# A change to a kernel

A Trainium2 kernel in raw Bass for eight cores. Each change is traced through the code before it is run; then its result is given, and at the end why.

## The inputs

From the reference program:

~~~python
kernel_name = 'mk_macaron_d1_jaxref_1024_eda2f7'
def setup_inputs(seed: int = 0):
    np.random.seed(seed)
    _w = jnp.asarray
    def _L0_attn_setup():
        import jax, jax.numpy as jnp
        import numpy as np
        from jax import lax
        D_MODEL = 1024
        N_HEADS = 8
        D_HEAD = 64
        D_INNER = N_HEADS * D_HEAD
        B, T = (4, 4096)
        LN_EPS = 1e-05
        NORM_EPS = 1e-12
        key = jax.random.key(seed)
        ks = jax.random.split(key, 6)
        s_proj = (2.0 / (D_MODEL + D_INNER)) ** 0.5
        x = jax.random.normal(ks[0], (B, T, D_MODEL), jnp.float32)
        Wq = jax.random.normal(ks[1], (D_MODEL, D_INNER), jnp.float32) * s_proj
        Wk = jax.random.normal(ks[2], (D_MODEL, D_INNER), jnp.float32) * s_proj
        Wv = jax.random.normal(ks[3], (D_MODEL, D_INNER), jnp.float32) * s_proj
        Wa = jax.random.normal(ks[4], (D_MODEL, D_INNER), jnp.float32) * s_proj
        ba = jnp.full((D_INNER,), 3.0, jnp.float32)
        Wo = jax.random.normal(ks[5], (D_INNER, D_MODEL), jnp.float32) * s_proj
        gamma = jnp.ones((D_MODEL,), jnp.float32)
        beta = jnp.zeros((D_MODEL,), jnp.float32)
        return {'x': x, 'Wq': Wq, 'Wk': Wk, 'Wv': Wv, 'Wa': Wa, 'ba': ba, 'Wo': Wo, 'gamma': gamma, 'beta': beta}
    _L0_attn_in = _L0_attn_setup()
    def _L0_ffn_setup():
        import jax, jax.numpy as jnp
        import numpy as np
        BS, L, D = (4, 2048, 1024)
        H, E, K = (8, 16, 2)
        HD = D // H
        I = 4096 // H
        key = jax.random.key(seed)
        ks = jax.random.split(key, 10)
        s = lambda k, shp, fan: jax.random.normal(k, shp, jnp.float32) / np.sqrt(fan)
        return {'x': jax.random.normal(ks[0], (BS, L, D), jnp.float32), 'Wm': s(ks[1], (D, D), D), 'bm': jnp.zeros((D,), jnp.float32), 'expert_emb': jax.random.normal(ks[2], (HD, E), jnp.float32), 'W1': s(ks[3], (E, HD, I), HD), 'b1': jnp.zeros((E, I), jnp.float32), 'W2': s(ks[4], (E, I, HD), I), 'b2': jnp.zeros((E, HD), jnp.float32), 'Wo': s(ks[5], (D, D), D), 'bo': jnp.zeros((D,), jnp.float32)}
    _L0_ffn_in = _L0_ffn_setup()
    _d = {
        "L0_attn_x": _L0_attn_in["x"],
        "L0_attn_Wq": _L0_attn_in["Wq"],
        "L0_attn_Wk": _L0_attn_in["Wk"],
        "L0_attn_Wv": _L0_attn_in["Wv"],
        "L0_attn_Wa": _L0_attn_in["Wa"],
        "L0_attn_ba": _L0_attn_in["ba"],
        "L0_attn_Wo": _L0_attn_in["Wo"],
        "L0_attn_gamma": _L0_attn_in["gamma"],
        "L0_attn_beta": _L0_attn_in["beta"],
        "L0_ffn_Wm": _L0_ffn_in["Wm"],
        "L0_ffn_bm": _L0_ffn_in["bm"],
        "L0_ffn_expert_emb": _L0_ffn_in["expert_emb"],
        "L0_ffn_W1": _L0_ffn_in["W1"],
        "L0_ffn_b1": _L0_ffn_in["b1"],
        "L0_ffn_W2": _L0_ffn_in["W2"],
        "L0_ffn_b2": _L0_ffn_in["b2"],
        "L0_ffn_Wo": _L0_ffn_in["Wo"],
        "L0_ffn_bo": _L0_ffn_in["bo"],
    }
    _x0 = _d["L0_attn_x"]
    _d["L0_attn_x"] = jax.random.normal(jax.random.fold_in(jax.random.key(seed), 1), (8, 4096, 1024), dtype=_x0.dtype)
    del _x0
    return _d
~~~

## The kernel

This version passes the check below. Parts that the changes do not touch are left out, as marked.

~~~python
import numpy as np
import ml_dtypes
from contextlib import ExitStack
import concourse.bass as bass
import concourse.mybir as mybir
from concourse.bass_utils import run_bass_kernel_spmd
F32 = mybir.dt.float32
BF16 = mybir.dt.bfloat16
I32 = mybir.dt.int32
AF = mybir.ActivationFunctionType
ALU = mybir.AluOpType
AX = mybir.AxisListType
D = 1024
T = 4096
NE = 16
H = 8
DI = 512
NB = 32
BPC = 4
NCH = NB // BPC
BS = 256
SUB = BPC * 128 * H
NX = (2 * SUB) // BS + NE - 1
NGRP = (NX + 3) // 4
LN_EPS = 1e-5
NORM_EPS_SQ = 1e-24
class Waiter:
    def __init__(self, eng):
        self.eng = eng
        self.seen = {}
    def wait_ge(self, sem, value):
        if value > 0 and self.seen.get(id(sem), 0) < value:
            self.eng.wait_ge(sem, value)
            self.seen[id(sem)] = value
class Ring:
    def __init__(self, slots):
        self.slots = slots
        self.count = 0
        self.slot = {}
        self.last = [None] * slots
    def take(self, key):
        i = self.count % self.slots
        before, self.last[i] = self.last[i], key
        self.slot[key] = i
        self.count += 1
        return i, before
PACK = 6
NWORD = (NX + PACK - 1) // PACK
class ExpertAddress:
    def __init__(self, eng, name, words, i, shift, size):
        self.eng = eng
        self.reg = eng.alloc_register(name)
        down = 4 * (i % PACK) - shift
        eng.reg_alu(self.reg, words[i // PACK], abs(down),
                    ALU.logical_shift_right if down >= 0 else ALU.logical_shift_left)
        eng.reg_alu(self.reg, self.reg, (NE - 1) << shift, ALU.bitwise_and)
        self.value = bass.RuntimeValue.of_register_unchecked(self.reg).with_bounds(
            min_val=0, max_val=(NE - 1) << shift)
        self.names = {eng.lower_val(self.value * size).name}
    def at(self, table, width):
        return table[:, bass.ds(self.value, width)]
    def used(self, instr):
        for a in instr.ins.ins:
            if isinstance(a, mybir.RegisterAccessPattern):
                self.names.add(a.regref)
        return instr
    def free(self):
        for n in sorted(self.names):
            self.eng.free_register(bass.RegisterHandle(n, self.eng.engine))
        self.eng.free_register(self.reg)
SEMS = """c_in w_wm w_w1 w_w2 w_wo w_t zx
xl0 xl1 xl2 xl3 xc0 xc1 xs0 xs1
xg0 xg1 xg2 xg3 yg0 yg1 yg2 sc0 sc1
ga0 ga1 ga2 ga3
p_wt p_we p_lb p_at p_h p_l p_rt p_rr p_et p_w1 p_y p_ct p_wo
a_xnT a_ex a_g a_cT
v_ini v_wt v_we v_st v_ln v_xn v_h v_r v_mb v_rt v_pos v_et v_xT v_y v_cm v_cb v_xo v_d v_dl w_rst w_rs2
tl0 tl1 tl2 tl3 tc0 tc1 ts0 ts1
q_tx q_z q_k q_n q_q q_v q_kt q_at q_o q_u q_wo
b_xT b_e b_sp b_sq b_kev b_nl b_eq b_ek b_sc b_v b_kT b_oT
u_ini u_ve u_rr u_ln b_r a_ln v_ve u_xn u_p u_pm u_n2 u_pk u_qt u_kt u_at u_sd u_uu u_su u_s2 u_x2
g_xr""".split()
def build_program():
    nc = bass.Bass("TRN2", target_bir_lowering=False)
    def din(name, shape, dt=F32):
        return nc.dram_tensor(name, shape, dt, kind="ExternalInput").ap()
    d_x = din("xin", [128, NB, D])
    d_wm = din("wm", [128, 8, D])
    d_wo = din("wo", [128, 8, D])
    d_w1 = din("w1", [4, 128, NE * 128])
    d_w2 = din("w2", [4, 128, NE * 128])
    d_emb = din("emb", [128, NE])
    d_b1 = din("b1", [128, 4, NE])
    d_b2 = din("b2", [1, NE * 128])
    d_bm = din("bm", [1, D])
    d_bmc = din("bmc", [128, H])
    d_bo = din("bo", [1, D])
    d_wq = din("wq", [128, 8, DI])
    d_wk = din("wk", [128, 8, DI])
    d_wv = din("wv", [128, 8, DI])
    d_wa = din("wa", [128, 8, DI])
    d_woa = din("woa", [128, 4, D])
    d_ba = din("ba", [128, 4])
    d_gamma = din("gamma", [128, 8])
    d_beta = din("beta", [128, 8])
    d_ident = din("ident", [128, 128], BF16)
    d_tri = din("tri", [128, 128], BF16)
    d_ones = din("ones", [128, 128], BF16)
    d_hmat = din("hmat", [128, 128], BF16)
    d_hilo = din("hilo", [2, 2])
    d_ce = din("ce", [128, NE])
    d_jv = din("jv", [128, 16])
    d_iob = din("iob", [1, 2, NWORD * PACK])
    d_rst = din("rst", [128, 512], BF16)
    d_rst128 = din("rst128", [128, 512], BF16)
    d_mask2 = din("mask2", [128, 2, 64], BF16)
    d_out = nc.dram_tensor("xo", [128, NB, D], F32, kind="ExternalOutput").ap()
    x1_d = nc.dram_tensor("x1_d", [128, NB, D], BF16).ap()
    x2_d = nc.dram_tensor("x2_d", [128, NB, D], BF16).ap()
    xd = [nc.dram_tensor(f"xd{i}", [NX * BS, 128], BF16).ap() for i in range(2)]
    yd = [nc.dram_tensor(f"yd{i}", [NX * BS, 128], BF16).ap() for i in range(3)]
    with ExitStack() as root:
        E = root.enter_context
        def sb(name, shape, dt):
            return E(nc.sbuf_tensor(name, shape, dt))
# ... lines 126 to 147 left out
        with ExitStack() as fs:
            F = fs.enter_context
            def fsb(name, shape, dt):
                return F(nc.sbuf_tensor(name, shape, dt))
# ... lines 152 to 156 left out
            xnT = fsb("xnT", [128, 8, 512], BF16)
            hs = [fsb(f"hs{i}", [128, BPC, D], BF16) for i in range(2)]
            xt = [fsb(f"xt{i}", [128, 4, 256], BF16) for i in range(4)]
            xT = [fsb(f"xT{i}", [128, 256], BF16) for i in range(3)]
# ... lines 161 to 181 left out
            ps_tp = F(nc.psum_tensor("ps_tp", [128, 2, 1024], BF16))
            ps_acc = F(nc.psum_tensor("ps_acc", [128, 2, 1024], F32))
            ps_y = F(nc.psum_tensor("ps_y", [128, 2, 512], F32))
# ... lines 185 to 191 left out
        with ExitStack() as asx:
            A = asx.enter_context
            def asb(name, shape, dt):
                return A(nc.sbuf_tensor(name, shape, dt))
# ... lines 196 to 213 left out
            vb = [asb(f"vb{i}", [128, 4, 512], BF16) for i in range(2)]
            kT = [asb(f"kT{i}", [128, 4, 128], BF16) for i in range(2)]
            at = [asb(f"at{i}", [128, 8, 128], BF16) for i in range(2)]
            oT = [asb(f"oT{i}", [128, 4, 128], BF16) for i in range(2)]
            st32 = asb("st32", [128, 4, 128], F32)
            stb = [asb(f"stb{i}", [128, 4, 128], BF16) for i in range(2)]
            su = asb("su", [128, 4, 64], F32)
            xr = [asb(f"xr{i}", [128, D], F32) for i in range(2)]
            x2s = [asb(f"x2s{i}", [128, D], BF16) for i in range(2)]
            tst = asb("tst", [128, 4, 2, 6], F32)
            tmv = asb("tmv", [128, 4, 2], F32)
            tr = asb("tr", [128, 6, 4], F32)
            rr = [asb(f"rr{i}", [128, 2, 4], F32) for i in range(3)]
            npm = [asb(f"npm{i}", [128, 4, 4], F32) for i in range(2)]
            dpe = [asb(f"dpe{i}", [128, 4, 4], F32) for i in range(2)]
            ee = [asb(f"ee{i}", [128, 3, 4, 4], F32) for i in range(2)]
            pj = A(nc.psum_tensor("pj", [128, 3, 512], F32))
            ps_t = A(nc.psum_tensor("ps_t", [128, 1024], BF16))
            ps_a = A(nc.psum_tensor("ps_a", [128, 2, 2, 4, 64], F32))
            ps_o = A(nc.psum_tensor("ps_o", [128, 4, 128], F32))
            ps_u = A(nc.psum_tensor("ps_u", [128, 4, 128], F32))
        s = {n: E(nc.semaphore(n + "_sem")) for n in SEMS}
        block = E(nc.Block())
        r_tp, r_acc, r_y, r_pj, r_t = Ring(2), Ring(2), Ring(2), Ring(3), Ring(1)
        def given_back(key):
            kind, n, i = key
            return {"WT": ("v_wt", n + 1), "WE": ("v_we", n + 1),
                    "AT": ("a_xnT", 4 * n + i + 1), "CT": ("a_cT", 4 * n + i + 1),
                    "ET": ("v_xT", NX * n + i + 1),
                    "H": ("v_h", 4 * n + i + 1), "W1": ("a_g", 4 * (NX * n + i) + 4),
                    "WO": ("v_xo", 4 * n + i + 1),
                    "L": ("v_st", n + 1), "RT": ("v_rt", n + 1), "RR": ("v_pos", n + 1),
                    "Y": ("v_y", NX * n + i + 1),
                    "TZ": ("b_e", 4 * n + i + 1), "TK": ("b_kev", 4 * n + i + 1),
                    "TN": ("u_n2", 4 * n + i + 1), "TQ": ("u_qt", 4 * n + i + 1),
                    "TV": ("b_v", 4 * n + i + 1), "TX": ("b_xT", 8 * n + 2 * i + 2),
                    "KT": ("b_kT", 4 * n + i + 1), "TO": ("u_x2", 8 * n + i + 1)}[kind]
        def steps(f):
            for t in range(-3, NCH + 2):
                yield [8 * f + c if 0 <= c < NCH else None for c in (t + 3, t + 2, t, t - 2)]
        LN_I = (2, 4, 6, 8)
        XN_I = (24, 25, 26, 27)
        AT_I = (0, 2, 4, 6)
        L_I, R_I, RT_I, RR_I = 8, 9, 16, 19
        CB_I = (23, 28, 33, 38)
        CT_I = (26, 31, 36, 41)
        CW_I = (28, 33, 38, 43)
        XO_I = (29, 34, 39, 44)
        XS_I = (30, 35, 40, 45)
        def ffn_done(W, f):
            W.wait_ge(s["v_xo"], 4 * NCH * (f + 1))
            W.wait_ge(s["xs0"], 16 * 2 * NCH * (f + 1))
            W.wait_ge(s["xs1"], 16 * 2 * NCH * (f + 1))
        def attention_done(W):
            W.wait_ge(s["u_x2"], 8 * NCH)
            W.wait_ge(s["ts0"], 16 * 2 * NCH)
            W.wait_ge(s["ts1"], 16 * 2 * NCH)
        @block.sync
        def _(e):
            W = Waiter(e)
            def load_experts(n, g):
                q = NGRP * n + g
                nb = min(4, NX - 4 * g)
                W.wait_ge(s["p_we"], 9)
                if q >= 4:
                    n0, g0 = divmod(q - 4, NGRP)
                    W.wait_ge(s["p_et"], NX * n0 + min(4 * g0 + 4, NX))
                W.wait_ge(s[f"sc{n % 2}"], 16 * 64 * (n // 2 + 1))
                e.dma_start(out=xt[q % 4][:, 0:nb, :],
                            in_=xd[n % 2][1024 * g:1024 * g + BS * nb, :].rearrange(
                                "(b p j) c -> p b (j c)", p=128, j=2)).then_inc(s[f"xg{q % 4}"], 16)
            def store_experts(n, g):
                q = NGRP * n + g
                nb = min(4, NX - 4 * g)
                W.wait_ge(s["v_y"], NX * n + min(4 * g + 4, NX))
                W.wait_ge(s["v_cb"], 4 * (n - 2))
                e.dma_start(out=yd[n % 3][1024 * g:1024 * g + BS * nb, :].rearrange(
                                "(b p j) c -> p b (j c)", p=128, j=2),
                            in_=ys[q % 3][:, 0:nb, :]).then_inc(s[f"yg{q % 3}"], 16)
            def ffn(f):
                half = [t[:].bitcast(BF16)[:, 0:D] for t in (xa if f else [])]
                xcv = [t[:].bitcast(BF16)[:, 0:D] if f else t[:] for t in xc]
                xov = [t[:] if f else t[:].bitcast(BF16)[:, 0:D] for t in xo]
                src = x2_d if f else d_x
                dst = d_out if f else x1_d
                e.dma_start(out=rst[:], in_=d_rst).then_inc(s["w_rst"], 16)
                e.dma_start(out=bmB[:], in_=d_bm.broadcast_to([128, D])).then_inc(s["w_rst"], 16)
                def load_blocks(n):
                    W.wait_ge(s["v_xn"], 4 * n)
                    for b in range(BPC):
                        e.dma_start(out=half[b] if f else xa[b][:],
                                    in_=src[:, 4 * (n % NCH) + b, :]).then_inc(s[f"xl{b}"], 16)
                load_blocks(NCH * f)
                for ln, a, ex, cb in steps(f):
                    if ex is not None:
                        load_experts(ex, 0)
                        load_experts(ex, 1)
                    for i in range(NX):
                        if ex is not None and i % 4 == 0:
                            if i // 4 + 2 < NGRP:
                                load_experts(ex, i // 4 + 2)
                            if i >= 4:
                                store_experts(ex, i // 4 - 1)
                        if ln is not None and i == 30 and (ln + 1) % NCH:
                            load_blocks(ln + 1)
                        if cb is not None and i in XS_I:
                            b = XS_I.index(i)
                            u = 4 * cb + b
                            W.wait_ge(s["v_xo"], u + 1)
                            e.dma_start(out=dst[:, 4 * (cb % NCH) + b, :],
                                        in_=xov[u % 2]).then_inc(s[f"xs{u % 2}"], 16)
                        if cb is not None:
                            for b in ((0, 1) if i == 12 else (2,) if i == XS_I[0] else (3,) if i == XS_I[1] else ()):
                                u = 4 * cb + b
                                W.wait_ge(s["v_xo"], u - 1)
                                W.wait_ge(s["v_ini"], 16)
                                e.dma_start(out=xcv[u % 2],
                                            in_=src[:, 4 * (cb % NCH) + b, :]).then_inc(s[f"xc{u % 2}"], 16)
                    if ex is not None:
                        store_experts(ex, NGRP - 1)
                W.wait_ge(s["xs0"], 16 * 2 * NCH * (f + 1))
                W.wait_ge(s["xs1"], 16 * 2 * NCH * (f + 1))
            def attention():
                ffn_done(W, 0)
                e.dma_start(out=rst128[:], in_=d_rst128).then_inc(s["w_rs2"], 16)
                for c in range(-3, NCH + 1):
                    for b in range(4):
                        if c + 3 < NCH and b == 2:
                            W.wait_ge(s["u_xn"], 4 * (c + 3))
                            for j in range(4):
                                e.dma_start(out=tx[j][:], in_=x1_d[:, 4 * (c + 3) + j, :]).then_inc(s[f"tl{j}"], 16)
                        if 0 <= c < NCH:
                            u = 4 * c + b
                            W.wait_ge(s["g_xr"], u - 1)
                            e.dma_start(out=txc[u % 2][:], in_=x1_d[:, u, :]).then_inc(s[f"tc{u % 2}"], 16)
                        u = 4 * c + b - 1
                        if 0 <= u < NB:
                            W.wait_ge(s["u_x2"], 2 * u + 2)
                            e.dma_start(out=x2_d[:, u, :], in_=x2s[u % 2][:]).then_inc(s[f"ts{u % 2}"], 16)
                W.wait_ge(s["ts0"], 16 * 2 * NCH)
                W.wait_ge(s["ts1"], 16 * 2 * NCH)
            for dst, src in [
                    (ident[:], d_ident), (tri[:], d_tri), (ones[:], d_ones), (hmat[:], d_hmat),
                    *((b1c[m][:], d_b1[:, m, :]) for m in range(4)), (hilo[:], d_hilo),
                    (ce[:], d_ce), (jv[:], d_jv), (iob[:], d_iob), (gam[:], d_gamma), (bet[:], d_beta),
                    (ba_raw[:], d_ba), (mask2[:], d_mask2),
                    (xo[0][0:2, :], d_b2[0:1, 0:D].broadcast_to([2, D])),
                    (xo[1][0:2, :], d_b2[0:1, D:2 * D].broadcast_to([2, D])),
                    (xc[0][0:2, :], d_bo.broadcast_to([2, D])), (xc[1][:, 0:H], d_bmc)]:
                e.dma_start(out=dst, in_=src).then_inc(s["c_in"], 16)
            ffn(0)
            attention()
            ffn(1)
        @block.gpsimd
        def _(e):
            W = Waiter(e)
            def scatter(n):
                W.wait_ge(s["zx"], 16 * 12)
                W.wait_ge(s["v_d"], n + 1)
                W.wait_ge(s["v_h"], 4 * n + 4)
                W.wait_ge(s["v_xT"], NX * (n - 1))
                for b in range(BPC):
                    for h in range(H):
                        for k in range(2):
                            e.indirect_dma_start(
                                out=xd[n % 2],
                                out_offset=bass.IndirectOffsetOnAxis(
                                    ap=pos[n % 5][:, k, 8 * b + h:8 * b + h + 1], axis=0),
                                in_=hs[n % 2][:, b, 128 * h:128 * (h + 1)],
                                in_offset=None).then_inc(s[f"sc{n % 2}"], 16)
            def gather(n):
                for j in range(3):
                    W.wait_ge(s[f"yg{j}"], 16 * (NGRP // 3) * (n + 1))
                for b in range(BPC):
                    u = 4 * n + b
                    W.wait_ge(s["v_cb"], u - 3)
                    for h in range(H):
                        for k in range(2):
                            e.indirect_dma_start(
                                out=gt[u % 4][:, h, k, :], out_offset=None, in_=yd[n % 3],
                                in_offset=bass.IndirectOffsetOnAxis(
                                    ap=pos[n % 5][:, k, 8 * b + h:8 * b + h + 1],
                                    axis=0)).then_inc(s[f"ga{u % 4}"], 16)
            def ffn(f):
                n0 = NCH * f
                for t in range(-1, NCH + 1):
                    if t + 1 < NCH:
                        scatter(n0 + t + 1)
                    if t >= 1:
                        gather(n0 + t - 1)
            e.dma_start(out=wm[:], in_=d_wm).then_inc(s["w_wm"], 16)
            e.dma_start(out=emb[:], in_=d_emb).then_inc(s["w_wm"], 16)
            for m in range(4):
                e.dma_start(out=w1[m][:], in_=d_w1[m]).then_inc(s["w_w1"], 16)
            for k in range(4):
                e.dma_start(out=w2[k][:], in_=d_w2[k]).then_inc(s["w_w2"], 16)
            e.dma_start(out=wo[:], in_=d_wo).then_inc(s["w_wo"], 16)
            ffn(0)
            ffn_done(W, 0)
            for dst, src in [(wa, d_wa), (wk, d_wk), (wq, d_wq), (wv, d_wv), (woa, d_woa)]:
                e.dma_start(out=dst[:], in_=src).then_inc(s["w_t"], 16)
            for u in range(NB):
                c, b = divmod(u, 4)
                W.wait_ge(s[f"tc{u % 2}"], 16 * (u // 2 + 1))
                W.wait_ge(s["u_rr"], 2 * (c + 1))
                W.wait_ge(s["u_x2"], 2 * (u - 1))
                e.tensor_scalar(out=xr[u % 2][:], in0=txc[u % 2][:], scalar1=rr[c % 3][:, 0, b:b + 1],
                                scalar2=rr[c % 3][:, 1, b:b + 1], op0=ALU.mult,
                                op1=ALU.add).then_inc(s["g_xr"], 1)
            attention_done(W)
            e.dma_start(out=wo[:], in_=d_wo).then_inc(s["w_wo"], 16)
            ffn(1)
        @block.tensor
        def _(e):
            W = Waiter(e)
            where = {}
            words = [e.alloc_register(f"pe_word{i}") for i in range(NWORD)]
            def mm(out, lhsT, rhs, start, stop):
                return e.matmul(out, lhsT, rhs, start=start, stop=stop, skip_group_check=True)
            def take(ring, key):
                slot, before = ring.take(key)
                if before is not None:
                    name, count = given_back(before)
                    W.wait_ge(s[name], count)
                return slot
            def we_transposes(k):
                p = take(r_tp, ("WT", k, 0))
                for h in range(H):
                    i = e.transpose(ps_tp[:, p, 128 * h:128 * (h + 1)], wm[:, k, 128 * h:128 * (h + 1)], ident[:])
                i.then_inc(s["p_wt"], 1)
            def logit_weights():
                W.wait_ge(s["c_in"], 16 * 20)
# ... lines 446 to 462 left out
            def expert_transposes(n, i):
                q = NGRP * n + i // 4
                W.wait_ge(s[f"xg{q % 4}"], 16 * (q // 4 + 1))
                p = take(r_tp, ("ET", n, i))
                e.transpose(ps_tp[:, p, 0:128], xt[q % 4][:, i % 4, 0:128], ident[:])
                e.transpose(ps_tp[:, p, 128:256], xt[q % 4][:, i % 4, 128:256],
                            ident[:]).then_inc(s["p_et"], 1)
# ... lines 470 to 494 left out
            def block_transposes(n, b):
                W.wait_ge(s["v_xn"], 4 * n + b + 1)
                p = take(r_tp, ("AT", n, b))
                for k in range(8):
                    i = e.transpose(ps_tp[:, p, 128 * k:128 * (k + 1)], xn[b][:, 128 * k:128 * (k + 1)], ident[:])
                i.then_inc(s["p_at"], 1)
            def block_h(n, b):
                W.wait_ge(s["a_xnT"], 4 * n + b + 1)
                p = take(r_acc, ("H", n, b))
                for k in range(8):
                    for half in range(2):
                        i = mm(ps_acc[:, p, 512 * half:512 * (half + 1)], xnT[:, k, 128 * b:128 * (b + 1)],
                               wm[:, k, 512 * half:512 * (half + 1)], k == 0, k == 7)
                i.then_inc(s["p_h"], 1)
            def chunk_logits(n):
                W.wait_ge(s["v_we"], 9)
                p = take(r_y, ("L", n, 0))
                for b in range(BPC):
                    for k in range(8):
                        i = mm(ps_y[:, p, 128 * b:128 * (b + 1)], xnT[:, k, 128 * b:128 * (b + 1)], we[:, k, :],
                               k == 0, k == 7)
                i.then_inc(s["p_l"], 1)
            def rank_totals(n):
                W.wait_ge(s["v_mb"], n + 1)
                p = take(r_y, ("RT", n, 0))
                mm(ps_y[:, p, :], ones[:], mb[:], True, True).then_inc(s["p_rt"], 1)
            def rank_in_block(n):
                p = take(r_y, ("RR", n, 0))
                mm(ps_y[:, p, :], tri[:], mb[:], True, True).then_inc(s["p_rr"], 1)
            def combined_transposes(n, b):
                u = 4 * n + b
                W.wait_ge(s["v_cb"], u + 1)
                p = take(r_tp, ("CT", n, b))
                for k in range(8):
                    i = e.transpose(ps_tp[:, p, 128 * k:128 * (k + 1)], cmb[u % 2][:, k, :], ident[:])
                i.then_inc(s["p_ct"], 1)
# ... lines 531 to 543 left out
            def ffn(f):
                for ln, a, ex, cb in steps(f):
                    if ex is not None:
                        W.wait_ge(s["v_et"], ex + 1)
                        e.reg_load(words, etp[ex % 3][:])
                        expert_transposes(ex, 0)
                        expert_transposes(ex, 1)
                        expert_up(ex, 0)
                    for i in range(NX):
                        if ex is not None:
                            if i + 2 < NX:
                                expert_transposes(ex, i + 2)
                            if i + 1 < NX:
                                expert_up(ex, i + 1)
                        if a is not None:
                            if i in AT_I:
                                block_transposes(a, AT_I.index(i))
                            if i - 1 in AT_I:
                                block_h(a, AT_I.index(i - 1))
                            if i == L_I:
                                chunk_logits(a)
                            if i == RT_I:
                                rank_totals(a)
                            if i == RR_I:
                                rank_in_block(a)
                        if cb is not None:
                            if i in CT_I:
                                combined_transposes(cb, CT_I.index(i))
                            if i in CW_I:
                                combined_out(cb, CW_I.index(i))
                        if ex is not None:
                            expert_down(ex, i)
            def features(c, kp):
                p = take(r_t, ("TX", c, kp))
                for j in range(2):
                    k = 2 * kp + j
                    for b in range(4):
                        W.wait_ge(s["u_xn"], 4 * c + b + 1)
                        i = e.transpose(ps_t[:, 512 * j + 128 * b:512 * j + 128 * (b + 1)],
                                        txn[b][:, 128 * k:128 * (k + 1)], ident[:])
                i.then_inc(s["q_tx"], 1)
            def project(kind, c, m, w, sem):
                W.wait_ge(s["b_xT"], 8 * c + 8)
                W.wait_ge(s["w_t"], 80)
                p = take(r_pj, (kind, c, m))
                for k in range(8):
                    i = mm(pj[:, p, :], w[:, k, 128 * m:128 * (m + 1)], txT[c % 2][:, k, :], k == 0, k == 7)
                i.then_inc(s[sem], 1)
            def norms(c, m):
                W.wait_ge(s["b_sq"], 4 * c + m + 1)
                p = take(r_pj, ("TN", c, m))
                mm(pj[:, p, :], hmat[:], ksq[m % 2][:], True, True).then_inc(s["q_n"], 1)
            def values(c, b):
                p = take(r_pj, ("TV", c, b))
                for k in range(8):
                    i = mm(pj[:, p, :], txT[c % 2][:, k, 128 * b:128 * (b + 1)], wv[:, k, :], k == 0, k == 7)
                i.then_inc(s["q_v"], 1)
# ... lines 601 to 637 left out
            def attention_out(u):
                c, b = divmod(u, 4)
                W.wait_ge(s["b_oT"], u + 1)
                for half in range(2):
                    p = take(r_pj, ("TO", c, 2 * b + half))
                    for m in range(4):
                        i = mm(pj[:, p, :], oT[u % 2][:, m, :], woa[:, m, 512 * half:512 * (half + 1)],
                               m == 0, m == 3)
                    i.then_inc(s["q_wo"], 1)
# ... lines 647 to 680 left out
        def _(e):
            W = Waiter(e)
            words = [e.alloc_register(f"act_word{i}") for i in range(NWORD)]
            def gelu(n, i):
                g = NX * n + i
                ad = ExpertAddress(e, f"act_x{g}", words, i, 0, 4)
                W.wait_ge(s["p_y"], g - 2)
                p = r_acc.slot[("W1", n, i)]
                for m in range(4):
                    W.wait_ge(s["p_w1"], 2 * g + 1 + m // 2)
                    ad.used(e.activation(out=hm[g % 3][:, m, :], in_=ps_acc[:, p, 256 * m:256 * (m + 1)],
                                         func=AF.Gelu, bias=ad.at(b1c[m], 1))).then_inc(s["a_g"], 1)
                ad.free()
            def ffn(f):
                for ln, a, ex, cb in steps(f):
                    if ex is not None:
                        W.wait_ge(s["v_et"], ex + 1)
                        e.reg_load(words, etp[ex % 3][:])
                        gelu(ex, 0)
                    for i in range(NX):
                        if ex is not None and i + 1 < NX:
                            gelu(ex, i + 1)
                        if a is not None:
                            if i in AT_I:
                                b = AT_I.index(i)
                                W.wait_ge(s["p_at"], 4 * a + b + 1)
                                W.wait_ge(s["p_l"], a)
                                e.copy(out=xnT[:, :, 128 * b:128 * (b + 1)],
                                       in_=ps_tp[:, r_tp.slot[("AT", a, b)], :].rearrange(
                                           "p (k t) -> p k t", k=8)).then_inc(s["a_xnT"], 1)
                            if i == R_I + 2:
                                W.wait_ge(s["v_dl"], a + 1)
                                e.activation(out=ra[:, 1, :], in_=ra[:, 0, :],
                                             func=AF.Exp).then_inc(s["a_ex"], 1)
                        if ln is not None and i == R_I + 2:
                            W.wait_ge(s["v_ve"], ln + 1)
                            e.activation(out=rstd[:], in_=rstd[:], func=AF.Ln).then_inc(s["a_ln"], 1)
                            W.wait_ge(s["a_ln"], 2 * ln + 1)
                            e.activation(out=rstd[:], in_=rstd[:], func=AF.Exp, scale=-0.5).then_inc(s["a_ln"], 1)
                        if cb is not None and i in CT_I:
                            b = CT_I.index(i)
                            u = 4 * cb + b
                            W.wait_ge(s["p_ct"], u + 1)
                            W.wait_ge(s["p_wo"], u - 1)
                            e.copy(out=cT[u % 2][:].rearrange("p k t -> p (k t)"),
                                   in_=ps_tp[:, r_tp.slot[("CT", cb, b)], :]).then_inc(s["a_cT"], 1)
            def attention():
                def rsqrt(n, dst, src):
                    W.wait_ge(s["u_ve"], n + 1)
                    W.wait_ge(s["b_r"], 2 * n)
                    e.activation(out=tr[:, 1, :], in_=src, func=AF.Ln).then_inc(s["b_r"], 1)
                    W.wait_ge(s["b_r"], 2 * n + 1)
                    e.activation(out=dst, in_=tr[:, 1, :], func=AF.Exp, scale=-0.5).then_inc(s["b_r"], 1)
# ... lines 734 to 832 left out
        def _(e):
            W = Waiter(e)
            done = {"v_ini": 0, "v_ln": 0, "v_r": 0, "u_ln": 0}
            def chain(instr, sem):
                instr.then_inc(s[sem], 1)
                done[sem] += 1
            def after(sem):
                W.wait_ge(s[sem], done[sem])
            def split_rows(dst, src):
                chain(e.tensor_copy(out=dst, in_=src), "v_ini")
                after("v_ini")
                chain(e.tensor_tensor(out=src, in0=src, in1=dst, op=ALU.subtract), "v_ini")
                after("v_ini")
                chain(e.tensor_scalar_mul(out=src, in0=src, scalar1=hilo[:, 1:2]), "v_ini")
                after("v_ini")
                chain(e.scalar_tensor_tensor(out=dst, in0=dst, scalar=hilo[:, 0:1], in1=src, op0=ALU.mult,
                                             op1=ALU.add), "v_ini")
# ... lines 850 to 860 left out
                chain(e.tensor_tensor(out=bml[:].rearrange("p (h t) -> p h t", h=H), in0=src, in1=hi,
                                      op=ALU.subtract), "v_ini")
            def logit_weights():
                for k in range(8):
                    W.wait_ge(s["p_wt"], k + 1)
                    W.wait_ge(s["p_we"], k - 1)
                    e.tensor_copy(out=wmT[k % 2], in_=ps_tp[:, r_tp.slot[("WT", k, 0)], :]).then_inc(s["v_wt"], 1)
                    W.wait_ge(s["p_we"], k + 1)
                    e.tensor_copy(out=we[:, k, :],
                                  in_=ps_y[:, r_y.slot[("WE", k, 0)], 0:128]).then_inc(s["v_we"], 1)
                W.wait_ge(s["p_we"], 9)
                e.tensor_copy(out=lbB[:], in_=ps_y[:, r_y.slot[("WE", 8, 0)], 0:128]).then_inc(s["v_we"], 1)
            def expert_in(n, i):
                g = NX * n + i
                W.wait_ge(s["p_et"], g + 1)
                W.wait_ge(s["p_w1"], 2 * (g - 2))
                e.tensor_copy(out=xT[g % 3][:],
                              in_=ps_tp[:, r_tp.slot[("ET", n, i)], 0:256]).then_inc(s["v_xT"], 1)
            def expert_out(n, i):
                g = NX * n + i
                q = NGRP * n + i // 4
                W.wait_ge(s["p_y"], g + 1)
                W.wait_ge(s[f"yg{q % 3}"], 16 * (q // 3))
                e.tensor_copy(out=ys[q % 3][:, i % 4, :],
                              in_=ps_y[:, r_y.slot[("Y", n, i)], 0:256]).then_inc(s["v_y"], 1)
            def ln_stats(f, n, b):
                if b == 0:
                    W.wait_ge(s["v_xn"], 4 * n)
                W.wait_ge(s[f"xl{b}"], 16 * (n + 1))
                src = xa[b][:].bitcast(BF16)[:, 0:D] if f else xa[b][:]
                for j in range(2):
                    chain(e.bn_stats(out=stats[:, b, j, :], in_=src[:, 512 * j:512 * (j + 1)]), "v_ln")
            def ln_var(n):
                after("v_ln")
                for b in range(BPC):
                    chain(e.bn_aggr(out=mv[:, b, :], in_=stats[:, b, :, :]), "v_ln")
                after("v_ln")
                W.wait_ge(s["a_ln"], 2 * n)
                e.tensor_scalar_add(out=rstd[:], in0=mv[:, :, 1], scalar1=LN_EPS).then_inc(s["v_ve"], 1)
            def ln_apply(f, n, b):
                W.wait_ge(s["a_ln"], 2 * n + 2)
                W.wait_ge(s["p_at"], 4 * (n - 1) + b + 1)
                W.wait_ge(s["p_we"], 9)
                src = xa[b][:].bitcast(BF16)[:, 0:D] if f else xa[b][:]
                e.tensor_scalar(out=xn[b][:], in0=src, scalar1=mv[:, b, 0:1], scalar2=rstd[:, b:b + 1],
                                op0=ALU.subtract, op1=ALU.mult).then_inc(s["v_xn"], 1)
            def h_out(n, b):
                W.wait_ge(s["p_h"], 4 * n + b + 1)
                W.wait_ge(s["w_rst"], 32 * (n // NCH + 1))
                W.wait_ge(s[f"sc{n % 2}"], 16 * 64 * (n // 2))
                e.tensor_tensor(out=hs[n % 2][:, b, :], in0=ps_acc[:, r_acc.slot[("H", n, b)], :], in1=bmB[:],
                                op=ALU.add).then_inc(s["v_h"], 1)
            lg, ex_ = ra[:, 0, :], ra[:, 1, :]
            def by_expert(t):
                return t.rearrange("p (g x) -> p g x", x=NE)
            def over(t):
                return t[:, :, None].broadcast_to([128, 32, NE])
            mx, kx, m2, k2, s1 = (r32[:, j, :] for j in range(5))
            cnt_nb, csum, base = (r16[:, j, :] for j in range(3))
            ceb = ce[:, None, :].broadcast_to([128, 32, NE])
            mbe = mb[:].rearrange("p (x g) -> p g x", g=32)
            def routing(n, part):
                g1, g2 = gate[n % 5][:, 0, :], gate[n % 5][:, 1, :]
                if part == 0:
                    after("v_r")
                    W.wait_ge(s["v_et"], n)
                    W.wait_ge(s["p_l"], n + 1)
                    e.tensor_tensor(out=lg.rearrange("p (b c) -> p b c", b=BPC),
                                    in0=ps_y[:, r_y.slot[("L", n, 0)], :].rearrange("p (b c) -> p b c", b=BPC),
                                    in1=lbB[:, None, :].broadcast_to([128, BPC, 128]),
                                    op=ALU.add).then_inc(s["v_st"], 1)
                    W.wait_ge(s["v_st"], n + 1)
                    chain(e.tensor_reduce(out=mx, in_=by_expert(lg), axis=AX.X, op=ALU.max), "v_r")
                if part == 1:
                    after("v_r")
                    e.tensor_tensor(out=by_expert(lg), in0=by_expert(lg), in1=over(mx),
                                    op=ALU.subtract).then_inc(s["v_dl"], 1)
                    W.wait_ge(s["v_dl"], n + 1)
                    chain(e.scalar_tensor_tensor(out=by_expert(key[:]), in0=by_expert(lg), scalar=0.0, in1=ceb,
                                                 op0=ALU.is_ge, op1=ALU.mult), "v_r")
                if part == 2:
                    after("v_r")
                    chain(e.tensor_reduce(out=kx, in_=by_expert(key[:]), axis=AX.X, op=ALU.max), "v_r")
                    after("v_r")
                    W.wait_ge(s["v_pos"], n)
                    chain(e.tensor_tensor(out=by_expert(m12[:, 0, :]), in0=by_expert(key[:]), in1=over(kx),
                                          op=ALU.is_equal), "v_r")
                if part == 3:
                    after("v_r")
                    W.wait_ge(s["a_ex"], n + 1)
                    chain(e.scalar_tensor_tensor(out=lg, in0=m12[:, 0, :], scalar=-2.0, in1=ex_, op0=ALU.mult,
                                                 op1=ALU.add), "v_r")
                    chain(e.tensor_reduce(out=s1, in_=by_expert(ex_), axis=AX.X, op=ALU.add), "v_r")
                    after("v_r")
                    chain(e.tensor_reduce(out=m2, in_=by_expert(lg), axis=AX.X, op=ALU.max), "v_r")
                if part == 4:
                    after("v_r")
                    chain(e.tensor_tensor(out=by_expert(lg), in0=by_expert(lg), in1=over(m2),
                                          op=ALU.subtract), "v_r")
# ... lines 960 to 962 left out
                if part == 5:
                    after("v_r")
                    chain(e.tensor_reduce(out=k2, in_=by_expert(key[:]), axis=AX.X, op=ALU.max), "v_r")
                    after("v_r")
                    chain(e.tensor_tensor(out=by_expert(m12[:, 1, :]), in0=by_expert(key[:]), in1=over(k2),
# ... lines 968 to 986 left out
                if part == 9:
# ... lines 988 to 991 left out
                    after("v_r")
                    chain(e.tensor_reduce(out=cnt_nb, in_=cmp3, axis=AX.X, op=ALU.add), "v_r")
                if part == 10:
                    after("v_r")
                    chain(e.tensor_tensor_scan(out=csum, data0=ones[:, 0:NE], data1=cnt_nb, initial=0.0,
                                               op0=ALU.mult, op1=ALU.add), "v_r")
                    after("v_r")
                    chain(e.tensor_tensor(out=base, in0=csum, in1=cnt_nb, op=ALU.subtract), "v_r")
                    after("v_r")
                    W.wait_ge(s["v_rt"], n + 1)
                    ex3 = excl[:].rearrange("p (x g) -> p x g", g=32)
                    chain(e.scalar_tensor_tensor(out=ex3, in0=base[:, :, None].broadcast_to([128, NE, 32]),
                                                 scalar=float(BS), in1=ex3, op0=ALU.mult, op1=ALU.add), "v_r")
                if part == 11:
                    after("v_r")
                    W.wait_ge(s["p_rr"], n + 1)
                    e.tensor_tensor(out=posf[:], in0=ps_y[:, r_y.slot[("RR", n, 0)], :], in1=excl[:],
                                    op=ALU.add).then_inc(s["v_pos"], 1)
                    W.wait_ge(s["v_pos"], n + 1)
                    for k in range(2):
                        chain(e.tensor_tensor(out=by_expert(ra[:, k, :]), in0=by_expert(m12[:, k, :]),
                                              in1=posf[:].rearrange("p (x g) -> p g x", g=32),
                                              op=ALU.mult), "v_r")
                if part == 12:
                    after("v_r")
                    W.wait_ge(s["v_cb"], 4 * (n - 4))
                    with nc.allow_low_precision(reason="sums of whole numbers below 2 ** 14"):
                        e.tensor_reduce(out=pos[n % 5][:].rearrange("p k g -> p (k g)"),
                                        in_=ra[:].rearrange("p k (g x) -> p (k g) x", x=NE), axis=AX.X,
                                        op=ALU.add).then_inc(s["v_d"], 1)
                    W.wait_ge(s["v_d"], n + 1)
                    chain(e.tensor_tensor(out=etf, in0=csum[0:1, None, :].broadcast_to([1, NWORD * PACK, NE]),
                                          in1=iob[:, 0, :, None].broadcast_to([1, NWORD * PACK, NE]), op=ALU.is_le), "v_r")
                if part == 13:
                    W.wait_ge(s["v_d"], n + 1)
                    after("v_r")
                    chain(e.tensor_reduce(out=ete, in_=etf, axis=AX.X, op=ALU.add), "v_r")
                    after("v_r")
                    W.wait_ge(s["p_y"], NX * (n - 2))
                    W.wait_ge(s["a_g"], 4 * NX * (n - 2))
                    chain(e.scalar_tensor_tensor(out=ete, in0=ete, scalar=float(NE - 1), in1=iob[:, 1, :],
                                                 op0=ALU.min, op1=ALU.mult), "v_r")
                    after("v_r")
                    with nc.allow_low_precision(reason="sums of whole numbers below 2 ** 24"):
                        e.tensor_reduce(out=etp[n % 3][:], in_=ete.rearrange("p (w j) -> p w j", j=PACK),
                                        axis=AX.X, op=ALU.add).then_inc(s["v_et"], 1)
            def combine(n, b, part):
                u = 4 * n + b
                gsel = [gate[n % 5][:, k, 8 * b:8 * b + 8, None].broadcast_to([128, 8, 128]) for k in range(2)]
                t = gt[u % 4]
                if part == 0:
                    W.wait_ge(s[f"ga{u % 4}"], 256 * (u // 4 + 1))
                    W.wait_ge(s["v_cb"], u)
                    W.wait_ge(s["p_ct"], u - 1)
                    e.tensor_tensor(out=cm1[:], in0=t[:, :, 0, :], in1=gsel[0], op=ALU.mult).then_inc(s["v_cm"], 1)
                    e.tensor_tensor(out=cmb[u % 2][:], in0=t[:, :, 1, :], in1=gsel[1],
                                    op=ALU.mult).then_inc(s["v_cm"], 1)
                else:
                    W.wait_ge(s["v_cm"], 2 * u + 2)
                    e.tensor_tensor(out=cmb[u % 2][:], in0=cmb[u % 2][:], in1=cm1[:],
                                    op=ALU.add).then_inc(s["v_cb"], 1)
            def block_out(f, n, b):
                u = 4 * n + b
                W.wait_ge(s["p_wo"], u + 1)
                W.wait_ge(s[f"xc{u % 2}"], 16 * (u // 2 + 1))
                W.wait_ge(s[f"xs{u % 2}"], 16 * (u // 2))
                e.scalar_tensor_tensor(
                    out=xo[u % 2][:] if f else xo[u % 2][:].bitcast(BF16)[:, 0:D],
                    in0=ps_acc[:, r_acc.slot[("WO", n, b)], :], scalar=0.5,
                    in1=xc[u % 2][:].bitcast(BF16)[:, 0:D] if f else xc[u % 2][:],
                    op0=ALU.mult, op1=ALU.add).then_inc(s["v_xo"], 1)
            def ffn(f):
                for ln, a, ex, cb in steps(f):
                    if ex is not None:
                        expert_in(ex, 0)
                        expert_in(ex, 1)
                    for i in range(NX):
                        if ex is not None and i + 2 < NX:
                            expert_in(ex, i + 2)
                        if a is not None:
                            if i - 1 in AT_I:
                                h_out(a, AT_I.index(i - 1))
                            if 0 <= i - R_I < 14:
                                routing(a, i - R_I)
                        if cb is not None:
                            if i in CB_I:
                                combine(cb, CB_I.index(i), 0)
                            if i - 1 in CB_I:
                                combine(cb, CB_I.index(i - 1), 1)
                            if i in XO_I:
                                block_out(f, cb, XO_I.index(i))
                        if ln is not None:
                            if i in LN_I:
                                ln_stats(f, ln, LN_I.index(i))
                            if i == LN_I[3] + 1:
                                ln_var(ln)
                            if i in XN_I:
                                ln_apply(f, ln, XN_I.index(i))
                        if ex is not None:
                            expert_out(ex, i)
            def token_stats(c):
# ... lines 1093 to 1105 left out
            def token_mid(c):
                W.wait_ge(s["b_r"], 4 * c + 2)
                r1 = tr[:, 2, :]
                chain(e.tensor_tensor(out=tr[:, 5, :], in0=tmv[:, :, 1], in1=r1, op=ALU.mult), "u_ln")
                after("u_ln")
                chain(e.tensor_tensor(out=tr[:, 5, :], in0=tr[:, 5, :], in1=r1, op=ALU.mult), "u_ln")
                after("u_ln")
                e.tensor_scalar_add(out=tr[:, 3, :], in0=tr[:, 5, :], scalar1=LN_EPS).then_inc(s["u_ve"], 1)
# ... lines 1114 to 1128 left out
            def state(u):
                c, b = divmod(u, 4)
                sc = ee[c % 2]
                W.wait_ge(s["q_u"], u + 1)
                W.wait_ge(s["b_sc"], 3 * (c + 1))
                W.wait_ge(s["u_su"], 2 * u)
                for r in (0, 64):
                    e.tensor_tensor(out=su[r:r + 64, :, :], in0=ps_u[r:r + 64, :, r:r + 64],
                                    in1=sc[r:r + 64, 2, :, b:b + 1].broadcast_to([64, 4, 64]),
                                    op=ALU.mult).then_inc(s["u_uu"], 1)
                W.wait_ge(s["u_s2"], u)
                e.tensor_tensor(out=st32[:], in0=st32[:], in1=sc[:, 1, :, b:b + 1].broadcast_to([128, 4, 128]),
                                op=ALU.mult).then_inc(s["u_sd"], 1)
                W.wait_ge(s["u_sd"], u + 1)
# ... lines 1143 to 1154 left out
            def token_out(u):
                c, b = divmod(u, 4)
                W.wait_ge(s["g_xr"], u + 1)
                W.wait_ge(s[f"ts{u % 2}"], 16 * (u // 2))
                for half in range(2):
                    W.wait_ge(s["q_wo"], 2 * u + half + 1)
                    e.tensor_tensor(out=x2s[u % 2][:, 512 * half:512 * (half + 1)],
                                    in0=pj[:, r_pj.slot[("TO", c, 2 * b + half)], :],
                                    in1=xr[u % 2][:, 512 * half:512 * (half + 1)],
                                    op=ALU.add).then_inc(s["u_x2"], 1)
# ... lines 1165 to 1240 left out
def _prep_shared(inputs):
    f32 = np.float32
    bf = ml_dtypes.bfloat16
    A = np.ascontiguousarray
    def a(name):
        return np.asarray(inputs[name], f32)
# ... lines 1247 to 1279 left out
def kernel(**inputs):
# ... lines 1281 to 1284 left out
    for c in range(8):
        m = dict(shared)
        m["xin"] = np.ascontiguousarray(x[c].reshape(NB, 128, D).transpose(1, 0, 2))
        in_maps.append(m)
    res = run_bass_kernel_spmd(nc, in_maps, core_ids=list(range(8)))
    outs = []
    for r in res.results:
        outs.append(np.asarray(r["xo"]).transpose(1, 0, 2).reshape(T, D))
    return np.stack(outs, axis=0).astype(np.float32)
~~~

## The check

Each version is built for the chip and then run in the instruction-level simulator with its race detector on. The run must end, and the outputs must be finite and agree with the reference within bounds. A version can fail by a data race, a semaphore race, a deadlock, NaN or inf, wrong values, a read of memory that it has not written, or a refusal by the build. The simulator fills memory that was never written with NaN and refuses most reads of bytes that still belong to an earlier tile.

## Change 1, to the kernel above

~~~diff
--- before.py
+++ after.py
@@ -367,6 +367,12 @@
         @block.gpsimd
         def _(e):
             W = Waiter(e)
+            behind = []
+            def three_on_their_way(sem, count):
+                if len(behind) >= 3:
+                    back, landed = behind[-3]
+                    W.wait_ge(s[back], landed)
+                behind.append((sem, count))
             def scatter(n):
                 W.wait_ge(s["zx"], 16 * 12)
                 W.wait_ge(s["v_d"], n + 1)
@@ -375,6 +381,7 @@
                 for b in range(BPC):
                     for h in range(H):
                         for k in range(2):
+                            three_on_their_way(f"sc{n % 2}", 16 * (64 * (n // 2) + 16 * b + 2 * h + k + 1))
                             e.indirect_dma_start(
                                 out=xd[n % 2],
                                 out_offset=bass.IndirectOffsetOnAxis(
@@ -389,6 +396,7 @@
                     W.wait_ge(s["v_cb"], u - 3)
                     for h in range(H):
                         for k in range(2):
+                            three_on_their_way(f"ga{u % 4}", 16 * (16 * (u // 4) + 2 * h + k + 1))
                             e.indirect_dma_start(
                                 out=gt[u % 4][:, h, k, :], out_offset=None, in_=yd[n % 3],
                                 in_offset=bass.IndirectOffsetOnAxis(
~~~

### Trace

1. Hunk by hunk.
   - Hunk 1 adds the list `behind` and `three_on_their_way(sem, count)` to the gpsimd block. Before each call's DMA it waits on the entry three back, then records the new one.
   - Hunk 2 calls it before each scatter DMA, with `sc{n % 2}` and a per-DMA cumulative count.
   - Hunk 3 calls it before each gather DMA, with `ga{u % 4}` and a per-DMA cumulative count.
   - No buffer, bank, shape or access pattern changes. Only waits on the Pool queue are added.

2. Are the scatter counts right? One chunk issues 4 × 8 × 2 = 64 DMAs on `sc{n % 2}`, each `.then_inc(s[f"sc{n%2}"], 16)`. For n = 0, b = 0, h = 0, k = 0 the count is 16 × (0+0+0+0+1) = 16. For b = 2, h = 3, k = 1 it is 16 × (32+6+1+1) = 640, which is the 40th DMA. The last, b = 3, h = 7, k = 1, gives 16 × 64 = 1024, equal to `16 * 64 * (n // 2 + 1)` in `load_experts`. At n = 15 the base is 64 × 7 and the last count is 8192. The arithmetic agrees with the increments.

3. Are the gather counts right? A block u issues 16 DMAs of 16 each, so 256 per use. u = 0 runs from 16 to 256; u = 4 returns to `ga0` with base 16 and ends at 512, matching `256 * (u // 4 + 1)` in `combine`. The last, u = 63, ends at 4096 on `ga3`. These counts hold too.

4. Can the throttle hang? Each added wait names a DMA already issued on this same queue, and no issued DMA needs a later Pool instruction to finish. Crossing from `scatter(n0+t+1)` to `gather(n0+t-1)`, `behind[-3]` names an `sc` count and then a `ga` count, both already issued. The attention phase issues no such DMA, so ffn(1) first waits on the last gathers of ffn(0), long landed. Every target is reached, so there is no deadlock.

5. What can satisfy the first added wait? DMAs 1, 2 and 3 of `scatter(0)` go out with `behind` of length 0, 1 and 2, so none waits. Before DMA 4, `behind[-3]` is `("sc0", 16)` and the queue executes `W.wait_ge(s["sc0"], 16)`. At that moment DMAs 1, 2 and 3 are all in flight, and all three increment `sc0`.

6. Is DMA 1 bound to supply those 16? The Trainium skill's DMA page says that the SDMA engines finish independently, that nothing orders DMAs across them, and that with two DMAs in flight on one semaphore a wait for the earlier one's count can be met by the later one's early increments. Indirect DMAs from Pool run through software descriptor generation, and all 16 engines post to the semaphore. Value 16 can therefore be a mixture from DMAs 1 to 3, or the whole of DMA 2. Issue order on Pool does not close this.

7. Does it recur? In the middle of `scatter(0)`, before DMA 41, the wait is for `behind[-3]`, DMA 38, at 608. DMAs 39 and 40 are on their way on `sc0` with nothing between them. In `gather`, before the fourth DMA of u = 0 the wait is `ga0` at 16 with three in flight. The pattern holds throughout both loops.

8. Did the older waits on these semaphores have the same shape? `load_experts` waits for 1024 × (n // 2 + 1) after all 64 DMAs. The next scatter on that semaphore, n + 2, first waits `v_xT >= NX * (n + 1)`, which follows the loads of chunk n. So at that wait no later increment exists, and it needs the full sum. `combine` likewise needs all 256, and the next use of that `ga` waits on `v_cb`. Those waits are full totals; the added ones are partial totals.

9. Does the early release damage data? Each scatter writes rows of `xd` selected by `pos`; each gather fills its own `gt[u % 4][:, h, k, :]`. Consumers still wait for the full totals, so the values stay correct even when the throttle opens early. No new data race, NaN or wrong value follows.

10. Weighing. Counts, progress and data all hold. What remains is a wait for a partial total while three DMAs increment the same semaphore, met at the fourth scatter DMA: different increments can satisfy it. The race detector is on, so a semaphore race on `sc0` is expected first, with `ga0` as a repetition. Only a detector that treats one queue's completions as ordered would let it through.

Verdict before the run: it fails with a semaphore race (chance of passing: 14 in 100).

### Result

The version failed with a semaphore race.

~~~text
SemaphoreRace: Pool (I-1330) waits for semaphore $122 sc0_sem >= 16, which can be met by Pool (I-1325) (incremented it to 16) and also by Pool (I-1329) (incremented it to 48): on hardware the wait may pass after either.
~~~

## Trying a fix

Steps 5 and 6 found this. I-1330 is the added wait `sc0_sem >= 16`, I-1325 the first scatter DMA and I-1329 the third. Where each added wait asks for a single DMA's count, the up to three DMAs in flight need distinct semaphores, with each DMA on one semaphore ordered after its predecessor; `ga` has the same slip.

~~~diff
--- before.py
+++ after.py
@@ -71,5 +71,5 @@
 SEMS = """c_in w_wm w_w1 w_w2 w_wo w_t zx
 xl0 xl1 xl2 xl3 xc0 xc1 xs0 xs1
-xg0 xg1 xg2 xg3 yg0 yg1 yg2 sc0 sc1
+xg0 xg1 xg2 xg3 yg0 yg1 yg2 sc0 sc1 sc2 sc3
 ga0 ga1 ga2 ga3
 p_wt p_we p_lb p_at p_h p_l p_rt p_rr p_et p_w1 p_y p_ct p_wo
@@ -279,5 +279,6 @@
                     n0, g0 = divmod(q - 4, NGRP)
                     W.wait_ge(s["p_et"], NX * n0 + min(4 * g0 + 4, NX))
-                W.wait_ge(s[f"sc{n % 2}"], 16 * 64 * (n // 2 + 1))
+                for j in range(4):
+                    W.wait_ge(s[f"sc{j}"], 16 * 16 * (n + 1))
                 e.dma_start(out=xt[q % 4][:, 0:nb, :],
                             in_=xd[n % 2][1024 * g:1024 * g + BS * nb, :].rearrange(
@@ -382,5 +383,6 @@
                     for h in range(H):
                         for k in range(2):
-                            three_on_their_way(f"sc{n % 2}", 16 * (64 * (n // 2) + 16 * b + 2 * h + k + 1))
+                            j = (2 * h + k) % 4
+                            three_on_their_way(f"sc{j}", 16 * (16 * n + (16 * b + 2 * h + k) // 4 + 1))
                             e.indirect_dma_start(
                                 out=xd[n % 2],
@@ -388,5 +390,5 @@
                                     ap=pos[n % 5][:, k, 8 * b + h:8 * b + h + 1], axis=0),
                                 in_=hs[n % 2][:, b, 128 * h:128 * (h + 1)],
-                                in_offset=None).then_inc(s[f"sc{n % 2}"], 16)
+                                in_offset=None).then_inc(s[f"sc{j}"], 16)
             def gather(n):
                 for j in range(3):
@@ -397,10 +399,11 @@
                     for h in range(H):
                         for k in range(2):
-                            three_on_their_way(f"ga{u % 4}", 16 * (16 * (u // 4) + 2 * h + k + 1))
+                            j = (2 * h + k) % 4
+                            three_on_their_way(f"ga{j}", 16 * (4 * u + (2 * h + k) // 4 + 1))
                             e.indirect_dma_start(
                                 out=gt[u % 4][:, h, k, :], out_offset=None, in_=yd[n % 3],
                                 in_offset=bass.IndirectOffsetOnAxis(
                                     ap=pos[n % 5][:, k, 8 * b + h:8 * b + h + 1],
-                                    axis=0)).then_inc(s[f"ga{u % 4}"], 16)
+                                    axis=0)).then_inc(s[f"ga{j}"], 16)
             def ffn(f):
                 n0 = NCH * f
@@ -916,5 +919,6 @@
                 W.wait_ge(s["p_h"], 4 * n + b + 1)
                 W.wait_ge(s["w_rst"], 32 * (n // NCH + 1))
-                W.wait_ge(s[f"sc{n % 2}"], 16 * 64 * (n // 2))
+                for j in range(4):
+                    W.wait_ge(s[f"sc{j}"], 16 * 16 * (n - 1))
                 e.tensor_tensor(out=hs[n % 2][:, b, :], in0=ps_acc[:, r_acc.slot[("H", n, b)], :], in1=bmB[:],
                                 op=ALU.add).then_inc(s["v_h"], 1)
@@ -1049,5 +1053,6 @@
                 t = gt[u % 4]
                 if part == 0:
-                    W.wait_ge(s[f"ga{u % 4}"], 256 * (u // 4 + 1))
+                    for j in range(4):
+                        W.wait_ge(s[f"ga{j}"], 64 * (u + 1))
                     W.wait_ge(s["v_cb"], u)
                     W.wait_ge(s["p_ct"], u - 1)
~~~

Four semaphores rotate per kind, so no two of the three DMAs in flight share one. The DMA four back is waited for before its semaphore is used again, which also makes the consumers' totals safe. Each chunk adds 256 to every `sc`, each block 64 to every `ga`; `h_out` needs the chunks through n - 2, hence n - 1. Two more semaphores are taken. The risks are a left-out wait with old counts and a fault hidden behind the first. Chance of passing: 88 in 100.

The patched version passed the check.

The run confirms that the rotation removes the reported race and that no other fault shows, in the simulator; the patched version was not run on a chip. It cures the fault. The limit of three stays, and no overlap is given up; the cost is `sc2` and `sc3`. The `ga` half was mended together with the `sc` half, so neither is proven alone. The left-out wait that the forecast feared did not show.

## Why change 1 failed

The rule comes from the message and from the Trainium skill's DMA page: a wait must not be reachable by different increments, and two DMAs in flight on one semaphore can reach a count before the earlier one has landed. An increment outside the count is safe once it is ordered after the counted ones or after the wait.

Before the change, these semaphores were waited on only for full totals of a chunk or block, and their next use was held back by `v_xT` or `v_cb`.

On a chip an early pass would loosen the limit of three, but by the code no bytes depend on it. `load_experts`, `h_out` and `combine` wait for full totals of 1024 per chunk or 256 per block, and reuse waits on `v_xT` or `v_cb`. Chip behaviour is not run.

The trace in hindsight. Steps 5 and 6 decided it, and the message confirms their site. Step 7 goes too far with "The pattern holds throughout both loops". After each change of semaphore the third DMA waits for the last DMA on the old one, for example 1024 on `sc0` after chunk 0 or 256 on `ga0` after block 0. That is a full total which only the complete set can meet. For the same reason step 8's "the added ones are partial totals" is not true of every added wait. The result settles step 10's doubt that the detector might treat one queue's completions as ordered: it does not here. Step 9's intact data follows from the printed waits, but the failing run stopped at the race and did not show it. The repeat on `ga0` was not shown by a run either; the patched version passed with both kinds mended.

To carry over. When a throttle waits for an earlier DMA by a partial count, check whether later DMAs already in flight increment the same semaphore. A limit of three that waits before each DMA for the one three back needs at least three semaphores in rotation, each wait asking for everything issued on its own.
